# A change to a kernel

A Trainium2 kernel in raw Bass. Each change is traced through the code before it is run; then its result is given, and at the end why.

## The inputs

From the reference program:

~~~python
kernel_name = 'mk_recurrent_d1_jaxref_r4_a7c597'
~~~

The reference program's inputs, by name, type and shape:

~~~text
L0_attn_x: float32 [2, 1024, 1024]
L0_attn_wq: float32 [1024, 1024]
L0_attn_wk: float32 [1024, 256]
L0_attn_wv: float32 [1024, 256]
L0_attn_wo: float32 [1024, 1024]
L0_ffn_qweight_gu: uint32 [128, 5504]
L0_ffn_qzeros_gu: uint32 [8, 688]
L0_ffn_scales_gu: float32 [8, 5504]
L0_ffn_g_idx_gu: int32 [1024]
L0_ffn_qweight_down: uint32 [344, 1024]
L0_ffn_qzeros_down: uint32 [21, 128]
L0_ffn_scales_down: float32 [21, 1024]
L0_ffn_g_idx_down: int32 [2752]
~~~

## The kernel

This version passes the check below. Parts that the changes do not touch are left out, as marked.

~~~python
from contextlib import ExitStack
import numpy as np
import concourse.bass as bass
from concourse import mybir
ALU = mybir.AluOpType
ACT = mybir.ActivationFunctionType
AX_X = mybir.AxisListType.X
F32 = mybir.dt.float32
F16 = mybir.dt.float16
BF16 = mybir.dt.bfloat16
I32 = mybir.dt.int32
U32 = mybir.dt.uint32
P = 128
B, S, D = 2, 1024, 1024
T = B * S
TT = T // P
ST = S // P
KT = D // P
HEADS, KV, HD = 32, 8, 32
REP = HEADS // KV
GROUPS = B * KV
QKV = (HEADS + 2 * KV) * HD
# ... lines 23 to 29 stand in the diff
FULL = 1024
INTER = 2752
G_GU, G_D = 8, 21
NIB = 8
FTILES = (INTER + P - 1) // P
FLAST = INTER - (FTILES - 1) * P
CHUNK = 2
CHUNKS = FTILES // CHUNK
TC = T // BANK
W_SCALE = 64.0
H_SCALE = 1.0 / 16.0
MASKED = -1e30
def at(m, u, off, unroll=2):
    k = u + off
    return m + k // unroll, k % unroll
def inside(m, u, n, unroll=2):
    return not isinstance(m, int) or 0 <= unroll * m + u < n
def wait_alone(eng, sem, count, seen):
    eng.wait_ge(sem, count)
    eng.sem_inc(seen, 1)
def make_masks(pool, ident, identb, maskb, zeros_done, masks_done):
    pool.memset(ident[:, :], 1.0)
    pool.memset(identb[:, :], 1.0)
    pool.memset(maskb[:, :], 0.0).then_inc(zeros_done, 1)
    pool.wait_ge(zeros_done, 1)
    pool.affine_select(out=ident[:, :], in_=ident[:, :], pattern=[[-1, P]], compare_op=ALU.is_equal,
                       fill=0.0, base=0, channel_multiplier=1)
    pool.affine_select(out=identb[:, :], in_=identb[:, :], pattern=[[-1, P]], compare_op=ALU.is_equal,
                       fill=0.0, base=0, channel_multiplier=1)
    pool.affine_select(out=maskb[:, :], in_=maskb[:, :], pattern=[[-1, P]], compare_op=ALU.is_ge,
                       fill=MASKED, base=0, channel_multiplier=1).then_inc(masks_done, 1)
def project_qkv(nc, x, wq, wk, wv, rope, qk_d, v_d, xT, ident, identb, maskb):
    with ExitStack() as ctx:
        def sb(name, shape, dt):
            return ctx.enter_context(nc.sbuf_tensor(name, shape, dt))
        def sem(name):
            return ctx.enter_context(nc.semaphore(name))
        xin = sb("xin", [P, 2, D], F32)
        xn = sb("xn", [P, 2, D], F32)
        xh = sb("xh", [P, 2, D], F16)
        xl = sb("xl", [P, 2, D], F16)
        bn = sb("bn", [P, 2, 6], F32)
        mv = sb("mv", [P, 2, 2], F32)
        std = sb("std", [P, 2, 1], F32)
        rstd = sb("rstd", [P, 2, 1], F32)
        eps = sb("eps", [P, 1], F32)
        xTc = sb("xTc", [P, 2, 2, KT, P], F16)
        w_in = sb("w_in", [P, 2, QKV], F32)
        w = sb("w", [P, 2, KT, QKV], F16)
        cs = sb("cs", [P, TT, 2, HALF], F32)
# ... lines 80 to 86 stand in the diff
        w_loaded = [sem(f"w_loaded{i}") for i in range(2)]
        cs_loaded = sem("cs_loaded")
        whi_done = sem("whi_done")
        wlo_done = sem("wlo_done")
        zeros_done = sem("zeros_done")
        masks_done = sem("masks_done")
        ones_set = sem("ones_set")
# ... lines 94 to 102 left out
        xl_done = sem("xl_done")
        xh_turned = sem("xh_turned")
        xl_turned = sem("xl_turned")
        xTh_done = sem("xTh_done")
        xTl_done = sem("xTl_done")
        xT_kept = sem("xT_kept")
        qkv_done = sem("qkv_done")
# ... lines 110 to 115 stand in the diff
        stored = [sem(f"stored{i}") for i in range(2)]
        qk_v = qk_d.rearrange("b g p t c -> b t p g c")
        v_v = v_d.rearrange("b g p t c -> b t p g c")
        w_parts = [(wq.rearrange("(p s) n -> p s n", s=KT), 0, HEADS * HD),
                   (wk.rearrange("(p s) n -> p s n", s=KT), HEADS * HD, KV * HD),
                   (wv.rearrange("(p s) n -> p s n", s=KT), QK * HD, KV * HD)]
        x_v = x.rearrange("b (t p) d -> (b t) p d", p=P)
        block = ctx.enter_context(nc.Block())
        @block.sync
        def _(sp):
            def load_x(m, u):
                if not inside(m, u, TT):
                    return
                if not isinstance(m, int) or m >= 1:
# ... lines 130 to 135 left out
                if s >= 2:
                    sp.wait_ge(wlo_done, s - 1)
                for w_dram, c0, n in w_parts:
                    sp.dma_start(w_in[:, s % 2, c0:c0 + n], w_dram[:, s, :]).then_inc(w_loaded[s % 2], 16)
            load_x(1, 0)
            load_x(1, 1)
            def step(b, m, u, ahead):
# ... lines 143 to 149 stand in the diff
                sp.dma_start(qk_v[b, 2 * m + u, :, :, REP * STACK:],
                             stack[:, u, HEADS:QK, :]).then_inc(stored[u], 16)
                sp.dma_start(v_v[b, 2 * m + u], v[:, u, :, :]).then_inc(stored[u], 16)
            half = ST // 2
            with sp.Fori(0, half) as m:
                for u in range(2):
                    load_x(m + 2, u)
                    step(0, m, u, True)
            with sp.Fori(0, half - 2) as m:
                for u in range(2):
                    load_x(m + 2 + half, u)
                    step(1, m, u, True)
            for m in range(half - 2, half):
                for u in range(2):
                    step(1, m, u, False)
            for u in range(2):
# ... lines 166 to 172 stand in the diff
                    return
                n = 2 * m + u
                pool.wait_ge(xh_done, n + 1)
                if not isinstance(m, int) or m >= 1:
                    pool.wait_ge(xl_turned, n - 1)
                pool.tensor_tensor(xl[:, u, :], xn[:, u, :], xh[:, u, :], ALU.subtract).then_inc(xl_done, 1)
# ... lines 179 to 187 left out
            def dup(m, u):
# ... lines 189 to 192 left out
                pool.tensor_copy(stack[:, u, 0:HEADS, HD:2 * HD], stack[:, u, 0:HEADS, 0:HD])
                pool.tensor_copy(stack[:, u, HEADS:QK, 2 * HD:STACK],
                                 stack[:, u, HEADS:QK, 0:HD]).then_inc(dup_done, 1)
            def step(m, u):
                low(*at(m, u, 2))
                keep(*at(m, u, 1))
# ... lines 199 to 209 left out
        def _(act):
# ... lines 211 to 214 left out
            def norm(m, u):
# ... lines 216 to 220 left out
                if not isinstance(m, int) or m >= 1:
                    act.wait_ge(xh_turned, n - 1)
                    act.wait_ge(xl_done, n - 1)
                act.activation(xh[:, u, :], xn[:, u, :], ACT.Copy).then_inc(xh_done, 1)
            def turned(m, u):
# ... lines 226 to 229 left out
                if not isinstance(m, int) or m >= 1:
                    act.wait_ge(qkv_done, n - 1)
                    act.wait_ge(xT_kept, n - 1)
                act.activation(xTc[:, u, 0, :, :], tr_ps[0][:, :, :], ACT.Copy).then_inc(xTh_done, 1)
            def post(m, u):
# ... lines 235 to 238 left out
                if not isinstance(m, int) or m >= 1:
                    act.wait_ge(stored[u], 48 * m)
                act.activation(v[:, u, :, 0:HD],
                               qkv_ps[u][:, QK * HD:QKV].rearrange("p (h c) -> p h c", h=KV),
                               ACT.Copy, scale=1.0 / W_SCALE).then_inc(v_done, 1)
                act.wait_ge(rot_done, n + 1)
                act.activation(stack[:, u, :, 0:HD], rot[:, :, :, :].rearrange("p h c f -> p h (c f)"),
                               ACT.Copy).then_inc(hi_done, 1)
            def step(m, u):
                norm(*at(m, u, 2))
                turned(*at(m, u, 1))
                post(m, u)
            act.wait_ge(eps_set, 1)
            act.wait_ge(ones_set, 1)
            norm(0, 0)
            for s in range(KT):
                act.wait_ge(w_loaded[s % 2], 48 * (s // 2 + 1))
                act.activation(w[:, 0, s, :], w_in[:, s % 2, :], ACT.Copy, scale=W_SCALE).then_inc(whi_done, 1)
# ... lines 257 to 266 left out
        def _(dve):
            def norm(m, u):
# ... lines 269 to 272 left out
                for h in range(2):
                    last = dve.bn_stats(bn[:, h, :], xin[:, u, h * BANK:(h + 1) * BANK])
# ... lines 275 to 278 left out
                dve.reciprocal(rstd[:, u, :], std[:, u, :]).then_inc(rstd_done, 1)
                dve.wait_ge(rstd_done, n + 1)
                if not isinstance(m, int) or m >= 1:
                    dve.wait_ge(xl_done, n - 1)
                dve.tensor_scalar(xn[:, u, :], xin[:, u, :], mv[:, u, 0:1], rstd[:, u, :],
                                  ALU.subtract, ALU.mult).then_inc(xn_done, 1)
            def turned(m, u):
# ... lines 286 to 289 left out
                if not isinstance(m, int) or m >= 1:
                    dve.wait_ge(qkv_done, n - 1)
                    dve.wait_ge(xT_kept, n - 1)
                dve.tensor_copy(xTc[:, u, 1, :, :], tr_ps[1][:, :, :]).then_inc(xTl_done, 1)
            def post(m, u):
# ... lines 295 to 298 left out
                pairs = qkv_ps[u][:, 0:QK * HD].rearrange("p (h f c) -> p c h f", h=QK, c=2)
                trig = cs[:, bass.ds(n, 1), :, :].rearrange("p t c f -> p c t f")
                for k, (c, q) in enumerate([(0, 0), (1, 1), (0, 1), (1, 0)]):
                    last = dve.tensor_tensor(rot_t[:, k, :, :], pairs[:, c, :, :],
                                             trig[:, q, :, :].to_broadcast([P, QK, HALF]), ALU.mult)
                last.then_inc(mult_done, 1)
                dve.wait_ge(mult_done, n + 1)
                if not isinstance(m, int) or 2 * m + u >= 1:
                    dve.wait_ge(hi_done, n)
# ... lines 308 to 313 stand in the diff
                                  stack[:, u, 0:HEADS, 0:HD], ALU.subtract)
                dve.tensor_tensor(stack[:, u, HEADS:QK, HD:2 * HD], full[:, HEADS:QK, :],
                                  stack[:, u, HEADS:QK, 0:HD], ALU.subtract).then_inc(lo_done, 1)
            def step(m, u):
                norm(*at(m, u, 2))
                turned(*at(m, u, 1))
# ... lines 320 to 322 left out
            for s in range(KT):
                dve.wait_ge(whi_done, s + 1)
                dve.scalar_tensor_tensor(w[:, 1, s, :], w_in[:, s % 2, :], W_SCALE, w[:, 0, s, :],
                                         ALU.mult, ALU.subtract).then_inc(wlo_done, 1)
# ... lines 327 to 337 left out
        def _(pe):
            def turn(m, u):
# ... lines 340 to 342 left out
                for part, (src, done, free, out) in enumerate([(xh, xh_done, xTh_done, xh_turned),
                                                               (xl, xl_done, xTl_done, xl_turned)]):
                    pe.wait_ge(done, n + 1)
                    if not isinstance(m, int) or n >= 1:
                        pe.wait_ge(free, n)
                    cols = src[:, u, :].rearrange("p (d s) -> p s d", s=KT)
                    for s in range(KT):
                        last = pe.transpose(tr_ps[part][:, s, :], cols[:, s, :], ident[:, :])
                    last.then_inc(out, 1)
            def products(m, u):
                if not inside(m, u, TT):
                    return
                n = 2 * m + u
# ... lines 356 to 362 stand in the diff
                        for c in range(QKV // BANK):
                            cols = slice(c * BANK, (c + 1) * BANK)
                            last = pe.matmul(qkv_ps[u][:, cols], xTc[:, u, xp, s, :], w[:, wp, s, cols],
                                             start=(s == 0 and k == 0), stop=(s == KT - 1 and k == 2))
                last.then_inc(qkv_done, 1)
            pe.wait_ge(masks_done, 1)
# ... lines 369 to 371 left out
            for u in range(2):
                turn(*at(0, u, 1))
                products(0, u)
            with pe.Fori(1, TT // 2 - 1) as m:
                for u in range(2):
                    turn(*at(m, u, 1))
                    products(m, u)
            turn(TT // 2 - 1, 1)
            products(TT // 2 - 1, 0)
            products(TT // 2 - 1, 1)
# ... lines 382 to 403 stand in the diff
        ones_set = sem("ones_set_a")
        k_done = sem("k_done")
        q_done = sem("q_done")
        mx_ready = sem("mx_ready")
        mx_taken = sem("mx_taken")
        shift_turned = sem("shift_turned")
        shift_done = sem("shift_done")
        q_turned = sem("q_turned")
# ... lines 412 to 426 stand in the diff
            for r in range(-3, 0):
                step(*at(0, 0, r, R))
            for r in range(R):
                step(0, r)
            with eng.Fori(1, NH // R - 1) as m:
                for r in range(R):
                    step(m, r)
            for r in range(R + 1):
                step(*at(NH // R - 1, 0, r, R))
        @block.sync
        def _(sp):
# ... lines 438 to 440 left out
            def load_v(g, u):
                sp.dma_start(vn[:, u, :, :], v_d.rearrange("b g p t c -> (b g) p t c")[g]
                             ).then_inc(v_loaded[u], 16)
            def store(g, u):
                sp.wait_ge(o_done, REP * (g + 1))
# ... lines 446 to 450 left out
            with sp.Fori(0, GROUPS // 2 - 1) as m:
                for u in range(2):
                    g = 2 * m + u
                    sp.wait_ge(q_turned, REP * (g + 1))
                    load_qk(g + 2, u)
                    sp.wait_ge(o_ready, REP * (g + 1))
# ... lines 457 to 463 left out
        def _(pe):
            def turn(m, r):
                if not exists(m, r):
                    return
                h, u = head(m, r), r // REP
                if not isinstance(m, int) or h >= 1:
                    pe.wait_ge(q_done, h)
                if not isinstance(m, int) or h >= 2:
                    pe.wait_ge(shift_done, h - 1)
                if r % REP == 0:
                    pe.wait_ge(qk_loaded[u], 16 * (m + 1))
                    for t in range(ST):
                        last = pe.transpose(tr_ps[0:STACK, t * P:(t + 1) * P],
                                            qkn[:, u, t, REP * STACK:], ident[:, :])
                    last.then_inc(k_turned, 1)
                    pe.wait_ge(k_done, 2 * m + u + 1)
                q = r % REP
                for t in range(ST):
                    last = pe.transpose(tr_ps[0:STACK, t * P:(t + 1) * P],
                                        qkn[:, u, t, q * STACK:(q + 1) * STACK], ident[:, :])
                last.then_inc(q_turned, 1)
            def turn_shifts(m, r):
                if not exists(m, r):
                    return
                h = head(m, r)
                pe.wait_ge(mx_taken, ST * (h + 1))
                pe.wait_ge(q_done, min(h + 2, NH) if isinstance(m, int) else h + 2)
                for t in range(ST):
                    last = pe.transpose(tr_ps[STACK:STACK + 1, t * P:(t + 1) * P], shift[:, r % 2, t:t + 1],
                                        ident[:, :])
                last.then_inc(shift_turned, 1)
            def maxima(m, r, t):
                if not exists(m, r):
                    return
                h, u, q = head(m, r), r // REP, r % REP
# ... lines 499 to 511 stand in the diff
                    return
                h, u, q = head(m, r), r // REP, r % REP
                if t == 0:
                    pe.wait_ge(shift_done, h + 1)
                if not isinstance(m, int) or ST * h + t >= 2:
                    pe.wait_ge(exp_done, ST * h + t - 1)
# ... lines 518 to 538 stand in the diff
            def step(m, r):
                for t in range(ST):
                    scores(m, r, t)
                    if t == 0:
                        turn_shifts(*at(m, r, 1, R))
                    maxima(*at(m, r, 2, R), t)
                    if t == 3:
                        turn(*at(m, r, 3, R))
                    outputs(*at(m, r, -1, R), t)
            steps(pe, step)
        @block.scalar
        def _(act):
            def queries(m, r):
                if not exists(m, r):
                    return
                h, u = head(m, r), r // REP
                if r % REP == 0:
                    act.wait_ge(k_turned, 2 * m + u + 1)
                    if not isinstance(m, int) or m >= 1:
                        act.wait_ge(sc_ready, ST * (h - REP))
                    act.activation(kT[0:STACK, u, :], tr_ps[0:STACK, :], ACT.Copy).then_inc(k_done, 1)
                act.wait_ge(q_turned, h + 1)
                if not isinstance(m, int) or h >= REP:
                    act.wait_ge(sc_ready, ST * (h - REP + 1))
                act.activation(qT[0:STACK, r % REP, :], tr_ps[0:STACK, :], ACT.Copy).then_inc(q_done, 1)
            def exps(m, r, t):
                if not exists(m, r):
                    return
                h = head(m, r)
                act.wait_ge(sc_ready, ST * h + t + 1)
                if t == 0 and (not isinstance(m, int) or h >= 2):
# ... lines 570 to 591 stand in the diff
                h = head(m, r)
# ... lines 593 to 630 stand in the diff
            return ctx.enter_context(nc.sbuf_tensor(name, shape, dt))
        def sem(name):
            return ctx.enter_context(nc.semaphore(name))
        a = sb("a", [P, 2, D], F32)
        ah = sb("ah", [P, 2, D], F16)
        al = sb("al", [P, 2, D], F16)
        aT = sb("aT", [P, 2, 2, KT, P], F16)
        w_in = sb("wo_in", [P, 2, D], F32)
        w = sb("wo", [P, 2, KT, D], F16)
        s_out = sb("s_out", [P, 2, D], F32)
        out_ps = [ctx.enter_context(nc.psum_tensor(f"out_ps{i}", [P, FULL], F32)) for i in range(2)]
        tr_ps = [ctx.enter_context(nc.psum_tensor(f"tro_ps{i}", [P, KT, P], F16)) for i in range(2)]
# ... lines 643 to 658 left out
        block = ctx.enter_context(nc.Block())
        @block.sync
        def _(sp):
            def load(b, m, u, wait):
                n = b * ST + 2 * m + u
                if wait:
                    sp.wait_ge(al_done, n - 1)
                sp.dma_start(a[:, u, :].rearrange("p (g c) -> p g c", g=KV), o_v[b, 2 * m + u]
# ... lines 667 to 673 left out
            with sp.Fori(1, ST // 2) as m:
                load(0, m, 0, True)
                load(0, m, 1, True)
            with sp.Fori(0, ST // 2) as m:
# ... lines 678 to 688 left out
        def _(act):
            def high(m, u):
# ... lines 691 to 694 left out
                if not isinstance(m, int) or m >= 1:
                    act.wait_ge(ah_turned, n - 1)
                    act.wait_ge(al_done, n - 1)
                act.activation(ah[:, u, :], a[:, u, :], ACT.Copy).then_inc(ah_done, 1)
            def turned(m, u):
# ... lines 700 to 703 left out
                if not isinstance(m, int) or m >= 1:
                    act.wait_ge(out_ready, n - 1)
                act.activation(aT[:, u, 0, :, :], tr_ps[0][:, :, :], ACT.Copy).then_inc(aTh_done, 1)
            def post(m, u):
# ... lines 708 to 711 left out
                if not isinstance(m, int) or m >= 1:
                    act.wait_ge(stored[u], 16 * m)
                act.activation(s_out[:, u, :], out_ps[u][:, :], ACT.Copy, scale=1.0 / W_SCALE
                               ).then_inc(out_done, 1)
            def step(m, u):
                high(*at(m, u, 2))
                turned(*at(m, u, 1))
                post(m, u)
            high(0, 0)
            for s in range(KT):
                act.wait_ge(w_loaded[s % 2], 16 * (s // 2 + 1))
                act.activation(w[:, 0, s, :], w_in[:, s % 2, :], ACT.Copy, scale=W_SCALE).then_inc(whi_done, 1)
# ... lines 724 to 732 left out
        def _(dve):
            def low(m, u):
                if not inside(m, u, TT):
                    return
                n = 2 * m + u
                dve.wait_ge(ah_done, n + 1)
                if not isinstance(m, int) or m >= 1:
                    dve.wait_ge(al_turned, n - 1)
                dve.tensor_tensor(al[:, u, :], a[:, u, :], ah[:, u, :], ALU.subtract).then_inc(al_done, 1)
            def turned(m, u):
# ... lines 743 to 746 left out
                if not isinstance(m, int) or m >= 1:
                    dve.wait_ge(out_ready, n - 1)
                dve.tensor_copy(aT[:, u, 1, :, :], tr_ps[1][:, :, :]).then_inc(aTl_done, 1)
            def step(m, u):
                low(*at(m, u, 2))
                turned(*at(m, u, 1))
            low(0, 0)
            for s in range(KT):
                dve.wait_ge(whi_done, s + 1)
                dve.scalar_tensor_tensor(w[:, 1, s, :], w_in[:, s % 2, :], W_SCALE, w[:, 0, s, :],
                                         ALU.mult, ALU.subtract).then_inc(wlo_done, 1)
# ... lines 758 to 766 left out
        def _(pe):
            def turn(m, u):
# ... lines 769 to 771 left out
                for part, (src, done, free, out) in enumerate([(ah, ah_done, aTh_done, ah_turned),
                                                               (al, al_done, aTl_done, al_turned)]):
                    pe.wait_ge(done, n + 1)
                    if not isinstance(m, int) or n >= 1:
                        pe.wait_ge(free, n)
                    for s in range(KT):
                        last = pe.transpose(tr_ps[part][:, s, :], src[:, u, s * P:(s + 1) * P], ident[:, :])
                    last.then_inc(out, 1)
            def products(m, u):
# ... lines 781 to 783 left out
                if not isinstance(m, int) or m >= 1:
                    pe.wait_ge(out_done, n - 1)
                for s in range(KT):
                    for k, (xp, wp) in enumerate([(0, 0), (0, 1), (1, 0)]):
                        for c in range(D // BANK):
                            cols = slice(c * BANK, (c + 1) * BANK)
# ... lines 790 to 795 left out
            for u in range(2):
                turn(*at(0, u, 1))
                products(0, u)
            with pe.Fori(1, TT // 2 - 1) as m:
                for u in range(2):
                    turn(*at(m, u, 1))
# ... lines 802 to 805 left out
def quant_tables(nc, scales_gu, zeros_gu, scales_d, zeros_d, g_idx_gu, lanes, sc_d, z_d, scd, zd, sel_gu):
    PIECE = 1376
    WORDS = PIECE // NIB
    R_GU, R_D = 64 + G_GU, 64 + G_D
    with ExitStack() as ctx:
        def sb(name, shape, dt):
            return ctx.enter_context(nc.sbuf_tensor(name, shape, dt))
        def sem(name):
            return ctx.enter_context(nc.semaphore(name))
        sc = sb("tb_sc", [R_D, 2, PIECE], F32)
        rest = sb("tb_rest", [R_D, PIECE], F32)
        hi = sb("tb_hi", [R_D, 2, PIECE], BF16)
        mid = sb("tb_mid", [R_D, PIECE], BF16)
        lo = sb("tb_lo", [R_D, PIECE], BF16)
# ... lines 820 to 833 left out
        def store(sp, n):
            sp.wait_ge(built, n + 1)
            c = slice(n * PIECE, (n + 1) * PIECE)
            sp.dma_start(sc_d[:, c], hi[0:R_GU, n % 2, :]).then_inc(stored[n % 2], 16)
            sp.dma_start(z_d[:, c], zt[0:R_GU, n % 2, :]).then_inc(stored[n % 2], 16)
        block = ctx.enter_context(nc.Block())
        @block.sync
        def _(sp):
# ... lines 842 to 844 left out
            for n, (s_ap, z_ap, g, cols) in enumerate(pieces):
# ... lines 846 to 856 left out
        def _(dve):
# ... lines 858 to 866 left out
            link(dve.tensor_scalar(idf[:, 0, :], idx[:, :], 0.0, float(G_GU), ALU.is_lt, ALU.mult))
            link(dve.tensor_tensor(idf[:, 1, :], idf[:, 0, :], idx[:, :], ALU.add))
            link(dve.tensor_scalar(idf[:, 0, :], idf[:, 1, :], 0.0, float(G_GU - 1), ALU.max, ALU.min))
            link(dve.tensor_scalar(sel_gu[0:R_GU, :], idf[:, 0, :], lanes[0:R_GU, 0:1], None, ALU.is_equal))
            for n, (_, _, g, cols) in enumerate(pieces):
# ... lines 872 to 877 left out
                hi_t = scd[0:rows, 0:cols] if last else hi[0:rows, u, 0:cols]
# ... lines 879 to 894 left out
                dve.tensor_copy(rest[0:1, 0:1], rest[0:1, 0:1]).then_inc(built, 1)
def feed_forward(nc, x, qw_gu, qw_d, g_idx_d, lanes, sc_d, z_d, scd, zd, sel_gu, xT, s_d, out):
    R_GU, R_D = 64 + G_GU, 64 + G_D
# ... lines 898 to 900 left out
    with ExitStack() as ctx:
        def sb(name, shape, dt):
            return ctx.enter_context(nc.sbuf_tensor(name, shape, dt))
        def sem(name):
            return ctx.enter_context(nc.semaphore(name))
# ... lines 906 to 1020 left out
        def _(pe):
            def rebuild(j, u, place):
                if place is None:
                    return
                kind, k = place
                if kind == "g":
# ... lines 1027 to 1030 left out
                    if not isinstance(n, int) or n >= 1:
# ... lines 1032 to 1037 left out
                else:
# ... lines 1039 to 1042 left out
                    for src, dst in ((zd, z_ps), (scd, s_ps)):
                        last = pe.matmul(dst[0:w, :], sel[:, u, 0:w], src[0:R_D, k * BANK:(k + 1) * BANK],
                                         start=True, stop=True)
                last.then_inc(zs_ready, 1)
            def gate_up(j, u):
                w = width(j)
                for t in range(TC):
# ... lines 1050 to 1053 left out
                    if not isinstance(j, int) or e >= 2:
                        pe.wait_ge(h_done, e - 1)
                    for s in range(KT):
                        if s % (KT // 2) == 0:
                            rebuild(j, u, places(j)[2 * t + s // (KT // 2)])
                        for k, (wp, xp) in enumerate([(0, 0), (0, 1), (1, 0)]):
                            for g, ps in ((0, gate_ps), (1, up_ps)):
                                last = pe.matmul(ps[t % 2][0:w, :], wg[:, u, wp, s, g * w:(g + 1) * w],
                                                 xT[:, xp, s, t * BANK:(t + 1) * BANK],
                                                 start=(s == 0 and k == 0), stop=(s == KT - 1 and k == 2))
                    last.then_inc(gu_ready, 1)
            def down(c):
# ... lines 1066 to 1068 left out
                for t in range(TT):
# ... lines 1070 to 1072 left out
                    for n in range(2):
                        i = DN * c + 2 * t + n
                        if not isinstance(c, int) or i >= 2:
                            pe.wait_ge(dn_taken, i - 1)
                        for e in range(CHUNK):
                            w = width(CHUNK * c + e)
                            for k, (hp, wp) in enumerate([(0, 0), (0, 1), (1, 0)]):
                                last = pe.matmul(dn_ps[n][:, :], hT[0:w, hp, e, t * P:(t + 1) * P],
                                                 wd[0:w, wp, e, n * BANK:(n + 1) * BANK],
# ... lines 1082 to 1096 left out
        def _(dve):
            def select(j, u):
                w = width(j)
                steps = [lambda: dve.tensor_scalar(idf[:, 0, 0:w], idx[:, u, 0:w], 0.0, float(G_D),
                                                   ALU.is_lt, ALU.mult),
                         lambda: dve.tensor_tensor(idf[:, 1, 0:w], idf[:, 0, 0:w], idx[:, u, 0:w], ALU.add),
# ... lines 1103 to 1105 left out
                for k, op in enumerate(steps):
# ... lines 1107 to 1110 left out
            def rebuild(j, u, place):
                if place is None:
                    return
                kind, k = place
                if kind == "g":
                    n, w, s_u = first_round(j + 1, "g") + k, width(j + 1), 1 - u
                    p, view = P, [slice(b * 2 * P, b * 2 * P + 2 * w) for b in range(2)]
# ... lines 1118 to 1123 left out
                    if w == P:
                        view = [slice(0, BANK)]
                else:
                    n, p, view = first_round(j, "d") + k, width(j), [slice(0, BANK)]
# ... lines 1128 to 1133 left out
                for v in view:
                    last = dve.tensor_tensor(dif[0:p, v], nib[0:p, v], z_ps[0:p, v], ALU.subtract)
                last.then_inc(dif_done, 1)
                dve.wait_ge(dif_done, n + 1)
                if not isinstance(n, int) or n >= 2:
                    dve.wait_ge(wlo_done, n - 1)
                for v in view:
                    last = dve.tensor_tensor(wf[0:p, k % 2, v], dif[0:p, v], s_ps[0:p, v], ALU.mult)
                last.then_inc(wf_done, 1)
            def gated(j, t):
                w, e = width(j), TC * j + t
                dve.wait_ge(silu_done, e + 1)
                dve.scalar_tensor_tensor(h[0:w, t % 2, :], up_ps[t % 2][0:w, :], H_SCALE / W_SCALE,
                                         h[0:w, t % 2, :], ALU.mult, ALU.mult).then_inc(h_done, 1)
# ... lines 1148 to 1153 left out
            def add(c, t, n):
                i = DN * c + 2 * t + n
                cols = slice(n * BANK, (n + 1) * BANK)
                dve.wait_ge(dn_ready, i + 1)
                dve.tensor_tensor(acc[:, t, cols], acc[:, t, cols], dn_ps[n][:, :], ALU.add).then_inc(dn_taken, 1)
            def weigh(k):
                t, n, u = k // 2, k % 2, k % 2
                cols = slice(n * BANK, (n + 1) * BANK)
                dve.wait_ge(g_done, k + 1)
                dve.wait_ge(xs_loaded[u], 32 * (k // 2 + 1))
                dve.tensor_tensor(acc[:, t, cols], acc[:, t, cols], s_in[:, u, :], ALU.mult).then_inc(prod_done, 1)
# ... lines 1165 to 1169 left out
            for k in range(DN):
                add(0, k // 2, k % 2)
            with dve.Fori(1, CHUNKS - 1) as c:
# ... lines 1173 to 1175 left out
                for k in range(DN):
                    add(c, k // 2, k % 2)
# ... lines 1178 to 1180 left out
            for k in range(DN + 2):
                if k < DN:
                    add(CHUNKS - 1, k // 2, k % 2)
# ... lines 1184 to 1186 left out
        def _(act):
            def high(j, u, place):
                if place is None:
                    return
                kind, k = place
                if kind == "g":
                    n, w = first_round(j + 1, "g") + k, width(j + 1)
                    act.wait_ge(wf_done, n + 1)
                    act.activation(wg[:, 1 - u, 0, 2 * k:2 * k + 2, 0:2 * w],
                                   wf[:, k % 2, :].rearrange("p (s f) -> p s f", s=2)[:, :, 0:2 * w],
                                   ACT.Copy).then_inc(whi_done, 1)
                else:
                    n, w = first_round(j, "d") + k, width(j)
                    act.wait_ge(wf_done, n + 1)
                    act.activation(wd[0:w, 0, u, k * BANK:(k + 1) * BANK], wf[0:w, k % 2, :],
                                   ACT.Copy).then_inc(whi_done, 1)
            def gated(j, u, t):
                w, e = width(j), TC * j + t
                act.wait_ge(gu_ready, e + 1)
                if not isinstance(e, int) or e >= 2:
                    act.wait_ge(hlo_done, e - 1)
                act.activation(h[0:w, t % 2, :], gate_ps[t % 2][0:w, :], ACT.Silu, scale=1.0 / W_SCALE
                               ).then_inc(silu_done, 1)
                act.wait_ge(h_done, e + 1)
                act.activation(hT[0:w, 0, u, t * BANK:(t + 1) * BANK], h[0:w, t % 2, :], ACT.Copy
# ... lines 1212 to 1226 left out
            for k in range(DN):
                t, n = k // 2, k % 2
                cols = slice(n * BANK, (n + 1) * BANK)
                act.wait_ge(dn_taken, DN * (CHUNKS - 1) + k + 1)
                act.activation(acc[:, t, cols], acc[:, t, cols], ACT.Silu, scale=1.0 / (W_SCALE * H_SCALE)
                               ).then_inc(g_done, 1)
        @block.gpsimd
        def _(pool):
            def low(j, u, place):
                if place is None:
                    return
                kind, k = place
                if kind == "g":
                    n, w = first_round(j + 1, "g") + k, width(j + 1)
                    s = slice(2 * k, 2 * k + 2)
                    pool.wait_ge(whi_done, n + 1)
                    pool.tensor_tensor(wg[:, 1 - u, 1, s, 0:2 * w],
                                       wf[:, k % 2, :].rearrange("p (s f) -> p s f", s=2)[:, :, 0:2 * w],
                                       wg[:, 1 - u, 0, s, 0:2 * w], ALU.subtract).then_inc(wlo_done, 1)
                else:
                    n, w = first_round(j, "d") + k, width(j)
                    cols = slice(k * BANK, (k + 1) * BANK)
                    pool.wait_ge(whi_done, n + 1)
                    pool.tensor_tensor(wd[0:w, 1, u, cols], wf[0:w, k % 2, :], wd[0:w, 0, u, cols],
                                       ALU.subtract).then_inc(wlo_done, 1)
            def gated(j, u, t):
                w, e = width(j), TC * j + t
                cols = slice(t * BANK, (t + 1) * BANK)
                pool.wait_ge(hhi_done, e + 1)
                pool.tensor_tensor(hT[0:w, 1, u, cols], h[0:w, t % 2, :], hT[0:w, 0, u, cols],
                                   ALU.subtract).then_inc(hlo_done, 1)
            def tile(j, u):
                for t in range(TC):
                    for half in range(2):
                        low(j, u, places(j)[2 * t + half])
                    gated(j, u, t)
            pool.memset(acc[:, :, :], 0.0).then_inc(acc_zeroed, 1)
            for k in range(ROUNDS):
                low(-1, 1, ("g", k))
# ... lines 1266 to 1270 left out
            for u in range(2):
                tile(CHUNK * (CHUNKS - 1) + u, u)
            for k in range(DN):
                t, n, u = k // 2, k % 2, k % 2
                cols = slice(n * BANK, (n + 1) * BANK)
                pool.wait_ge(prod_done, k + 1)
# ... lines 1277 to 1283 stand in the diff
    z_d = nc.dram_tensor("zero_scratch", (64 + G_GU, 2 * INTER), BF16, kind="Internal").ap()
    with ExitStack() as ctx:
        def sb(name, shape, dt):
            return ctx.enter_context(nc.sbuf_tensor(name, shape, dt))
        xT = sb("xT", [P, 2, KT, T], F16)
        ident = sb("ident", [P, P], F16)
        with ExitStack() as attn:
            identb = attn.enter_context(nc.sbuf_tensor("identb", [P, P], BF16))
            maskb = attn.enter_context(nc.sbuf_tensor("maskb", [P, P], BF16))
            project_qkv(nc, x, wq, wk, wv, rope, qk_d, v_d, xT, ident, identb, maskb)
            attend(nc, qk_d, v_d, o_d, ident, identb, maskb)
# ... lines 1295 to 1299 left out
        with nc.semaphore("lanes_loaded") as lanes_loaded, nc.Block() as block:
# ... lines 1301 to 1306 left out
def rope_table():
    f32 = np.float32
    freqs = (f32(1.0) / np.power(f32(THETA), np.arange(0, HD, 2, dtype=f32) / f32(HD))).astype(f32)
    ang = np.outer(np.arange(S, dtype=f32), freqs).astype(f32)
    both = np.stack([np.cos(ang), np.sin(ang)], axis=1).astype(f32) / f32(W_SCALE)
    both = np.tile(both.reshape(ST, P, 2, HALF), (B, 1, 1, 1))
# ... lines 1313 to 1316 left out
def kernel(L0_attn_x, L0_attn_wq, L0_attn_wk, L0_attn_wv, L0_attn_wo, L0_ffn_qweight_gu, L0_ffn_qzeros_gu,
# ... lines 1318 to 1327 left out
    for name, a in given.items():
        a = np.ascontiguousarray(a)
        arrays[f"in_{name}"] = a
        args.append(nc.dram_tensor(f"in_{name}", a.shape, mybir.dt.from_np(a.dtype), kind="ExternalInput").ap())
    out = nc.dram_tensor("out", (B, S, D), F32, kind="ExternalOutput").ap()
# ... lines 1333 to 1335 left out
~~~

## The check

Each version is built for the chip and then run in the instruction-level simulator with its race detector on. The run must end, and the outputs must be finite and agree with the reference within bounds. A version can fail by a data race, a semaphore race, a deadlock, NaN or inf, wrong values, a read of memory that it has not written, or a refusal by the build. The simulator fills memory that was never written with NaN and refuses most reads of bytes that still belong to an earlier tile.

## Change 1, to the kernel above

~~~diff
--- before.py
+++ after.py
@@ -23,7 +23,8 @@
 QK = HEADS + KV
 HALF = HD // 2
 STACK = 3 * HD
-VW = HD + 1
+VH = HD + 1
+VW = VH + HD
 EPS = 1e-5
 THETA = 10000.0
 BANK = 512
@@ -80,7 +81,7 @@
         rot_t = sb("rot_t", [P, 4, QK, HALF], F32)
         rot = sb("rot", [P, QK, 2, HALF], F32)
         stack = sb("stack", [P, 2, QK, STACK], F16)
-        v = sb("v", [P, 2, KV, VW], F32)
+        v = sb("v", [P, 2, KV, VW], F16)
         qkv_ps = [ctx.enter_context(nc.psum_tensor(f"qkv_ps{i}", [P, QKV], F32)) for i in range(2)]
         tr_ps = [ctx.enter_context(nc.psum_tensor(f"tr_ps{i}", [P, KT, P], F16)) for i in range(2)]
         x_loaded = [sem(f"x_loaded{i}") for i in range(2)]
@@ -110,6 +111,7 @@
         mult_done = sem("mult_done")
         rot_done = sem("rot_done")
         v_done = sem("v_done")
+        vlo_done = sem("vlo_done")
         hi_done = sem("hi_done")
         dup_done = sem("dup_done")
         lo_done = sem("lo_done")
@@ -143,7 +145,7 @@
                 n = b * ST + 2 * m + u
                 sp.wait_ge(lo_done, n + 1)
                 sp.wait_ge(dup_done, n + 1)
-                sp.wait_ge(v_done, n + 1)
+                sp.wait_ge(vlo_done, n + 1)
                 sp.dma_start(qk_v[b, 2 * m + u, :, :, 0:REP * STACK],
                              stack[:, u, 0:HEADS, :].rearrange("p (g r) c -> p g (r c)", r=REP)
                              ).then_inc(stored[u], 16)
@@ -166,7 +168,7 @@
                 sp.wait_ge(stored[u], 16 * 3 * TT // 2)
         @block.gpsimd
         def _(pool):
-            pool.memset(v[:, :, :, HD:VW], 1.0).then_inc(ones_set, 1)
+            pool.memset(v[:, :, :, HD:VH], 1.0).then_inc(ones_set, 1)
             make_masks(pool, ident, identb, maskb, zeros_done, masks_done)
             def low(m, u):
                 if not inside(m, u, TT):
@@ -308,6 +310,11 @@
                 dve.tensor_tensor(rot[:, :, 0, :], rot_t[:, 0, :, :], rot_t[:, 1, :, :], ALU.subtract)
                 dve.tensor_tensor(rot[:, :, 1, :], rot_t[:, 2, :, :], rot_t[:, 3, :, :],
                                   ALU.add).then_inc(rot_done, 1)
+                dve.wait_ge(v_done, n + 1)
+                dve.scalar_tensor_tensor(v[:, u, :, VH:VW],
+                                         qkv_ps[u][:, QK * HD:QKV].rearrange("p (h c) -> p h c", h=KV),
+                                         1.0 / W_SCALE, v[:, u, :, 0:HD], ALU.mult, ALU.subtract
+                                         ).then_inc(vlo_done, 1)
                 dve.wait_ge(hi_done, n + 1)
                 full = rot[:, :, :, :].rearrange("p h c f -> p h (c f)")
                 dve.tensor_tensor(stack[:, u, 0:HEADS, 2 * HD:STACK], full[:, 0:HEADS, :],
@@ -356,7 +363,7 @@
                 pe.wait_ge(xTh_done, n + 1)
                 pe.wait_ge(xTl_done, n + 1)
                 if not isinstance(m, int) or m >= 1:
-                    pe.wait_ge(v_done, n - 1)
+                    pe.wait_ge(vlo_done, n - 1)
                     pe.wait_ge(mult_done, n - 1)
                 for s in range(KT):
                     for k, (xp, wp) in enumerate([(0, 0), (0, 1), (1, 0)]):
@@ -382,22 +389,27 @@
 def attend(nc, qk_d, v_d, o_d, ident, identb, maskb):
     NH = B * HEADS
     R = 2 * REP
+    POOL_TILES = [0, 1, 2, 4, 5]
+    DVE_TILES = [3, 6, 7]
     with ExitStack() as ctx:
         def sb(name, shape, dt):
             return ctx.enter_context(nc.sbuf_tensor(name, shape, dt))
         def sem(name):
             return ctx.enter_context(nc.semaphore(name))
         qkn = sb("qkn", [P, 2, ST, (REP + 1) * STACK], F16)
-        vn = sb("vn", [P, 2, ST, VW], F32)
+        vn = sb("vn", [P, 2, ST, VW], F16)
         qT = sb("qT", [P, REP, S], F16)
         kT = sb("kT", [P, 2, S], F16)
         probs = sb("probs", [P, 2, ST, S], F32)
+        p_hi = probs[:, :, :, :].bitcast(BF16).rearrange("p u t (s c) -> p u t s c", c=2)[:, :, :, :, 1]
+        p_lo = sb("p_lo", [P, 2, ST, S], F16)
         shift = sb("shift", [P, 2, ST], F16)
         rsum = sb("rsum", [P, ST], F32)
+        o_lo = sb("o_lo", [P, BANK // VW, HD], F32)
         o = sb("o", [P, 2, ST, REP * HD], F32)
         sc_ps = [ctx.enter_context(nc.psum_tensor(f"sc_ps{i}", [P, FULL], F32)) for i in range(2)]
         mx_ps = ctx.enter_context(nc.psum_tensor("mx_ps", [P, FULL], F32))
-        o_ps = ctx.enter_context(nc.psum_tensor("o_ps", [P, ST, VW + 1], F32))
+        o_ps = ctx.enter_context(nc.psum_tensor("o_ps", [P, BANK], F32))
         tr_ps = ctx.enter_context(nc.psum_tensor("tr_ps", [P, S], F16))
         qk_loaded = [sem(f"qk_loaded{i}") for i in range(2)]
         v_loaded = [sem(f"v_loaded{i}") for i in range(2)]
@@ -412,15 +424,27 @@
         k_turned = sem("k_turned")
         sc_ready = sem("sc_ready")
         exp_done = sem("exp_done")
-        exp_seen = sem("exp_seen")
-        masked = sem("masked")
+        lo_pool = sem("lo_pool")
+        lo_dve = sem("lo_dve")
         o_ready = sem("o_ready")
         rsum_done = sem("rsum_done")
+        o_added = sem("o_added")
         o_done = sem("o_done")
         o_stored = [sem(f"o_stored{i}") for i in range(2)]
         block = ctx.enter_context(nc.Block())
         def head(m, r):
             return R * m + r
+        def lows(eng, tiles, done):
+            def run(m, r):
+                if not exists(m, r):
+                    return
+                for n, t in enumerate(tiles):
+                    eng.wait_ge(exp_done, ST * head(m, r) + t + 1)
+                    if n == 0 and (not isinstance(m, int) or head(m, r) >= 2):
+                        eng.wait_ge(o_ready, head(m, r) - 1)
+                    eng.tensor_tensor(p_lo[:, r % 2, t, t * P:], probs[:, r % 2, t, t * P:],
+                                      p_hi[:, r % 2, t, t * P:], ALU.subtract).then_inc(done, 1)
+            return run
         def exists(m, r):
             return inside(m, r, NH, R)
         def steps(eng, step):
@@ -499,13 +523,16 @@
                 if t == 0:
                     pe.wait_ge(q_done, h + 1)
                     pe.wait_ge(k_done, 2 * m + u + 1)
-                if not isinstance(m, int) or h or t:
-                    pe.wait_ge(mx_taken, ST * h + t)
-                for c in range(0, (t + 1) * P, BANK):
-                    e = min(c + BANK, (t + 1) * P)
-                    pe.matmul(mx_ps[:, c:e], qT[0:STACK, q, t * P:(t + 1) * P], kT[0:STACK, u, c:e],
-                              start=True, stop=(e < (t + 1) * P))
-                pe.matmul(mx_ps[:, t * P:(t + 1) * P], identb[:, :], maskb[:, :],
+                w = (t + 1) * P
+                b = t % 2 * BANK if w <= BANK else 0
+                before = ST * h + (t if w > BANK else max(t - 1, 0))
+                if not isinstance(before, int) or before >= 1:
+                    pe.wait_ge(mx_taken, before)
+                for c in range(0, w, BANK):
+                    e = min(c + BANK, w)
+                    pe.matmul(mx_ps[:, b + c:b + e], qT[0:STACK, q, t * P:(t + 1) * P], kT[0:STACK, u, c:e],
+                              start=True, stop=(e < w))
+                pe.matmul(mx_ps[:, b + t * P:b + w], identb[:, :], maskb[:, :],
                           start=False, stop=True).then_inc(mx_ready, 1)
             def scores(m, r, t):
                 if not exists(m, r):
@@ -518,21 +545,32 @@
                 for c in range(t * P // BANK * BANK, S, BANK):
                     b = max(c, t * P)
                     last = pe.matmul(sc_ps[t % 2][:, b:c + BANK], kT[0:STACK + 1, u, t * P:(t + 1) * P],
-                                     qT[0:STACK + 1, q, b:c + BANK], start=True, stop=True)
+                                     qT[0:STACK + 1, q, b:c + BANK], start=True, stop=(b > t * P))
+                    if b == t * P:
+                        last = pe.matmul(sc_ps[t % 2][:, b:b + P], maskb[:, :], identb[:, :],
+                                         start=False, stop=True)
                 last.then_inc(sc_ready, 1)
             def outputs(m, r, t):
                 if not exists(m, r):
                     return
-                h, u = head(m, r), r // REP
+                h, u, q = head(m, r), r // REP, slice(t * P, (t + 1) * P)
                 if t == 0:
-                    pe.wait_ge(masked, h + 1)
                     if r % REP == 0:
                         pe.wait_ge(v_loaded[u], 16 * (m + 1))
+                    pe.wait_ge(lo_pool, len(POOL_TILES) * (h + 1))
+                    pe.wait_ge(lo_dve, len(DVE_TILES) * (h + 1))
                     if not isinstance(m, int) or h >= 1:
                         pe.wait_ge(o_done, h)
+                c = t * VW
+                wide = c + VW <= BANK
                 for k in range(t + 1):
-                    last = pe.matmul(o_ps[:, t, 0:VW], probs[:, r % 2, k, t * P:(t + 1) * P], vn[:, u, k, :],
-                                     start=(k == 0), stop=(k == t))
+                    hi, lo = p_hi[:, r % 2, k, q], p_lo[:, r % 2, k, q]
+                    if wide:
+                        pe.matmul(o_ps[:, c:c + VW], hi, vn[:, u, k, :], start=(k == 0), stop=False)
+                    else:
+                        pe.matmul(o_ps[:, c:c + VH], hi, vn[:, u, k, 0:VH], start=(k == 0), stop=False)
+                        pe.matmul(o_ps[:, c:c + HD], hi, vn[:, u, k, VH:VW], start=False, stop=False)
+                    last = pe.matmul(o_ps[:, c:c + VH], lo, vn[:, u, k, 0:VH], start=False, stop=(k == t))
                 if t == ST - 1:
                     last.then_inc(o_ready, 1)
             pe.wait_ge(ones_set, 1)
@@ -570,22 +608,24 @@
                     act.wait_ge(o_ready, h - 1)
                 act.activation(probs[:, r % 2, t, t * P:], sc_ps[t % 2][:, t * P:], ACT.Exp,
                                scale=float(1.0 / np.sqrt(HD))).then_inc(exp_done, 1)
+            def shifts(m, r):
+                if not exists(m, r):
+                    return
+                h = head(m, r)
+                act.wait_ge(shift_turned, h + 1)
+                act.activation(qT[STACK:STACK + 1, r % REP, :], tr_ps[STACK:STACK + 1, :], ACT.Copy
+                               ).then_inc(shift_done, 1)
             def step(m, r):
                 for t in range(ST):
                     exps(m, r, t)
+                    if t == 0:
+                        shifts(*at(m, r, 1, R))
                     if t == 3:
                         queries(*at(m, r, 3, R))
             steps(act, step)
         @block.vector
         def _(dve):
             dve.memset(kT[STACK:STACK + 1, :, :], 1.0).then_inc(ones_set, 1)
-            def shifts(m, r):
-                if not exists(m, r):
-                    return
-                h = head(m, r)
-                dve.wait_ge(shift_turned, h + 1)
-                dve.tensor_copy(qT[STACK:STACK + 1, r % REP, :], tr_ps[STACK:STACK + 1, :]
-                                ).then_inc(shift_done, 1)
             def maxima(m, r, t):
                 if not exists(m, r):
                     return
@@ -593,38 +633,42 @@
                 dve.wait_ge(mx_ready, ST * h + t + 1)
                 if t == 0 and (not isinstance(m, int) or h >= 2):
                     dve.wait_ge(shift_turned, h - 1)
-                dve.tensor_reduce(shift[:, r % 2, t:t + 1], mx_ps[:, 0:(t + 1) * P], AX_X, ALU.max,
+                w = (t + 1) * P
+                b = t % 2 * BANK if w <= BANK else 0
+                dve.tensor_reduce(shift[:, r % 2, t:t + 1], mx_ps[:, b:b + w], AX_X, ALU.max,
                                   negate=True).then_inc(mx_taken, 1)
             def normalise(m, r):
                 if not exists(m, r):
                     return
                 h, u, q = head(m, r), r // REP, r % REP
+                wide = BANK // VW
+                sums = o_ps[:, 0:wide * VW].rearrange("p (t c) -> p t c", c=VW)
+                rest = o_ps[:, wide * VW:wide * VW + VH]
                 dve.wait_ge(o_ready, h + 1)
-                dve.reciprocal(rsum[:, :], o_ps[:, :, HD]).then_inc(rsum_done, 1)
-                dve.wait_ge(rsum_done, h + 1)
                 if q == 0 and (not isinstance(m, int) or m >= 1):
                     dve.wait_ge(o_stored[u], 16 * m)
-                dve.tensor_tensor(o[:, u, :, q * HD:(q + 1) * HD], o_ps[:, :, 0:HD],
-                                  rsum[:, :].unsqueeze(2).to_broadcast([P, ST, HD]), ALU.mult).then_inc(o_done, 1)
+                o_q = o[:, u, :, q * HD:(q + 1) * HD]
+                dve.reciprocal(rsum[:, 0:wide], sums[:, :, HD])
+                dve.reciprocal(rsum[:, wide:ST], rest[:, HD:VH]).then_inc(rsum_done, 1)
+                dve.tensor_copy(o_lo[:, :, :], sums[:, :, VH:VW]).then_inc(o_added, 1)
+                dve.wait_ge(o_added, 2 * h + 1)
+                dve.tensor_tensor(o_lo[:, :, :], sums[:, :, 0:HD], o_lo[:, :, :], ALU.add).then_inc(o_added, 1)
+                dve.wait_ge(rsum_done, h + 1)
+                dve.tensor_scalar(o_q[:, wide, :], rest[:, 0:HD], rsum[:, wide:ST], None, ALU.mult)
+                dve.wait_ge(o_added, 2 * h + 2)
+                dve.tensor_tensor(o_q[:, 0:wide, :], o_lo[:, :, :],
+                                  rsum[:, 0:wide].unsqueeze(2).to_broadcast([P, wide, HD]), ALU.mult
+                                  ).then_inc(o_done, 1)
+            low = lows(dve, DVE_TILES, lo_dve)
             def step(m, r):
-                shifts(*at(m, r, 1, R))
                 for t in range(ST):
                     maxima(*at(m, r, 2, R), t)
+                low(m, r)
                 normalise(*at(m, r, -1, R))
             steps(dve, step)
         @block.gpsimd
         def _(pool):
-            def causal(m, r):
-                if not exists(m, r):
-                    return
-                h = head(m, r)
-                wait_alone(pool, exp_done, ST * (h + 1), exp_seen)
-                for t in range(ST):
-                    blk = probs[:, r % 2, t, t * P:(t + 1) * P]
-                    last = pool.affine_select(out=blk, in_=blk, pattern=[[1, P]], compare_op=ALU.is_ge,
-                                              fill=0.0, base=0, channel_multiplier=-1)
-                last.then_inc(masked, 1)
-            steps(pool, causal)
+            steps(pool, lows(pool, POOL_TILES, lo_pool))
 def project_out(nc, o_d, wo, s_d, ident):
     with ExitStack() as ctx:
         def sb(name, shape, dt):
@@ -1277,7 +1321,7 @@
                 pool.tensor_tensor(acc[:, t, cols], acc[:, t, cols], x_in[:, u, :], ALU.add).then_inc(sum_done, 1)
 def build(nc, x, wq, wk, wv, wo, qw_gu, qz_gu, sc_gu, gi_gu, qw_d, qz_d, sc_dn, gi_d, rope, lanes_in, out):
     qk_d = nc.dram_tensor("qk_scratch", (B, KV, P, ST, (REP + 1) * STACK), F16, kind="Internal").ap()
-    v_d = nc.dram_tensor("v_scratch", (B, KV, P, ST, VW), F32, kind="Internal").ap()
+    v_d = nc.dram_tensor("v_scratch", (B, KV, P, ST, VW), F16, kind="Internal").ap()
     o_d = nc.dram_tensor("o_scratch", (B, KV, P, ST, REP * HD), F32, kind="Internal").ap()
     s_d = nc.dram_tensor("s_scratch", (T, D), F32, kind="Internal").ap()
     sc_d = nc.dram_tensor("scale_scratch", (64 + G_GU, 2 * INTER), BF16, kind="Internal").ap()
~~~

### Trace

1. The hunks in order.
 - VH=33, VW=65.
 - `v` becomes F16 [P,2,8,65]; `vlo_done` is added.
 - The sync store and the PE `products` wait on `vlo_done` in place of `v_done`.
 - The ones memset covers column 32 only.
 - DVE `post` gains a `scalar_tensor_tensor` into columns 33:65.
 - In `attend`: F16 `vn`, a BF16 view `p_hi` of `probs`, new `p_lo` and `o_lo`, `o_ps` as one [P,512] bank, `lo_pool`, `lo_dve`, `o_added`, and `lows`.
 - PE `maxima` alternates banks for t<4.
 - `scores` adds the mask by matmul; `outputs` uses hi/lo products.
 - `shifts` moves from DVE to ACT; `normalise` is rewritten; Pool's `causal` becomes `lows`.
 - `v_d` becomes F16.

2. Low half of v. ACT writes `v[:, u, :, 0:HD]` and increments `v_done`, then waits on `rot_done`. DVE increments `rot_done` before `dve.wait_ge(v_done, n + 1)`, so there is no cycle. The new op takes one PSUM input (columns 1280:1536) and one SBUF input, which is legal. Does ACT touch that PSUM bank at the same time? ACT's own v read has completed by `v_done`, and it next reads `rot` in SBUF. PE rewrites `qkv_ps[u]` only after `vlo_done >= n-1`, i.e. tile n-2 is finished, and `vlo_done` implies `v_done`.

3. Store of v. The WAR against the DMA of tile n-2 is covered by ACT's `stored[u]` wait at 48*m, which the `v_done` chain carries to DVE. The DMA count per slot is not changed by the printed lines. Columns 0:32 come from ACT, 32 from the memset (ACT waits on `ones_set`), 33:65 from DVE. All 65 are written before `sp.wait_ge(vlo_done, n + 1)` passes. `v`, `v_d` and `vn` agree in dtype and in width 65.

4. Space in `attend`, bytes per partition: qkn 15360, vn 2080, qT 8192, kT 4096, probs 65536, p_lo 32768, shift and rsum 64, o_lo 896, o 8192, xT 65536, ident/identb/maskb 768. The sum is 203488 against about 212992 usable, about 9 KiB spare. PSUM: 4+2+1+1 = 8 banks, exactly full.

5. PE `maxima` banks, head h.
 - t=0 uses bank 0 and waits 8h; t=1 uses bank 1 and also waits 8h. Both cover tile 7 of the previous head.
 - t=2 reuses bank 0 at 8h+1 (t=0 taken); t=3 reuses bank 1 at 8h+2.
 - t=4 has w=640, spans both banks, and waits 8h+4. t=7 waits 8h+7.
 At h=0, t=0 and 1, `before` is 0 and no wait is needed. DVE computes the same `b` and reads `b:b+w`, which the scores matmul wrote in full. The mask lands on `b+t*P:b+w`, inside columns just written. These reads close.

6. Mask in `scores`. `maskb[p,j]` is -1e30 where j>p. `maskb.T @ identb` gives partition j, column p: masked where key exceeds query, which is right for the key-by-query layout. For t=1, the chunk 128:512 starts with stop False, 128:256 gets the mask with start False on set bits, then 512:1024 starts in another bank. For t=4, c=512=b and the mask follows. `last` is the final matmul either way. Exp of about -1.8e29 is 0, so no infinity arises.

7. `p_hi` takes 16-bit element 1 of each F32 word, the upper half, so it is a truncated BF16; its 2-byte offset meets the element alignment stated by the Trainium skill's SBUF page. `p_lo` is the remainder in F16, below about 2^-7 for p near 1. Together with v_hi and v_lo, only lo·v_lo and rounding are lost. Is BF16 stationary with F16 moving legal? Both are 2-byte types, and the Trainium skill makes LDWEIGHTS a separate instruction; it does not mention a ban on this mix. Some build risk remains here.

8. Order on `probs` and `p_lo`. Pool has tiles 0,1,2,4,5 and DVE has 3,6,7: all eight, once each. Each waits for `exp_done >= 8h+t+1`. `outputs(h)` waits for 5(h+1) and 3(h+1), so every exp and every low is behind it. Rewriting slot h%2 waits for `o_ready >= h-1`, i.e. outputs(h-2) complete; later tiles follow on the same engine. ACT's rewrite of `probs` has the same wait, and outputs(h-2) itself followed all lows of h-2. For k<=t the columns t*P onward lie inside the written `k*P:` range.

9. `o_ps`. Tile t starts at 65t: t=6 ends at 455; t=7 would end at 520, so it uses 455:488 and a second matmul into 455:487. All eight groups share one bank. Does a later start destroy an earlier tile? The Trainium skill's PSUM page says `first_mm` clears bits over the bank, not data, and groups here run one after another, each finished before the next k=0. Within t=1, hi at k=0 sets 65 columns, lo adds to 33, and k=1 adds to both. In tiles 0 to 6 no matmul with stop=True addresses the 32 v_lo columns; that page reports no observable effect of `last_mm` on hardware.

10. `normalise`. `sums` is [P,7,65] over 0:455 and `rest` is 455:488; the denominators are columns 32 and 487. `o_lo` is copied (o_added 2h+1), added to the PSUM part (2h+2), then scaled; each reader waits for the right value, and `rsum_done` precedes both uses of `rsum`. The add has one PSUM input. For t=7 the v_lo part is already accumulated. Reuse of `o_lo` and `rsum` at h+1 follows `o_ready`, which follows `o_done` of h. PE overwrites `o_ps` after `o_done >= h`, incremented by the last op in DVE's strict FIFO.

11. ACT `shifts`. In step s ACT runs exps(s,0), shifts(s+1), exps(s,1..3), queries(s+3). PE runs scores(s,0), turn_shifts(s+1), then later turn(s+3). turn_shifts needs maxima(s+1), which DVE did in step s-1, and queries(s+2), from ACT's step s-1. turn(s+3) waits for `shift_done >= s+2`, i.e. shifts(s+1), so PE never writes `tr_ps` while ACT reads row 96. Row 96 of slot (s+1)%4 was last read by scores(s-3), before this transpose in PE order. In the prologue, step -1 turns shifts(0) after maxima(0) of step -2 and queries(1), needing `q_done >= 2`: met.

12. Cycle through the DVE. Step s is maxima(s+2), low(s), normalise(s-1). PE's outputs(s-1,0) needs low(s-1) and normalise(s-2), both in DVE step s-1. low(s) needs exps(s,7), hence PE scores(s,7), which sits behind maxima(s+2,6), taken earlier by DVE. normalise(s-1) needs only outputs(s-1,7). The extra ninth epilogue step covers outputs and normalise of head 63. No cycle appears.

13. The removed `causal` took `exp_seen` and `masked` with it; no printed line still waits on either. The load gates on `o_ready` and the store gate on `o_done` keep one increment per head.

14. No fault was found. The riskiest new access is the hi product reading `probs` through `p_hi`, ordered by `pe.wait_ge(lo_pool, ...)` and `pe.wait_ge(lo_dve, ...)`. What remains is the acceptance of the mixed BF16/F16 matmul. The forecast is a pass.

Verdict before the run: it passes the check (chance of passing: 80 in 100).

### Result

The version passed the check.

## Why change 1 passed

A near version read memory that it had not written, or went out of bounds:

~~~text
RuntimeError: Attempt to read data for psum tensor mx_ps (id: 7) accessed memory that's potentially conflicting with
  - qkv_ps1 (line 85, 
~~~

From that version to this one:

~~~diff
--- before.py
+++ after.py
@@ -634,5 +634,7 @@
                 if t == 0 and (not isinstance(m, int) or h >= 2):
                     dve.wait_ge(shift_turned, h - 1)
-                dve.tensor_reduce(shift[:, r % 2, t:t + 1], mx_ps[:, 0:(t + 1) * P], AX_X, ALU.max,
+                w = (t + 1) * P
+                b = t % 2 * BANK if w <= BANK else 0
+                dve.tensor_reduce(shift[:, r % 2, t:t + 1], mx_ps[:, b:b + w], AX_X, ALU.max,
                                   negate=True).then_inc(mx_taken, 1)
             def normalise(m, r):
~~~

The riskiest edit is splitting `maxima` over two banks. PE picks `b = t % 2 * BANK if w <= BANK else 0` and writes `b:b+w`. DVE must read the same columns, and `mx_ps[:, b:b + w]` does.

The near version kept `mx_ps[:, 0:(t + 1) * P]` on DVE. At h=0, t=0, PE writes 0:128. At t=1 it writes 512:768, yet DVE would read 0:256, so 128:256 need not yet have been written by `attend`. The message says a read of `mx_ps` met bytes that may still belong to `qkv_ps1`, an earlier tensor in that PSUM. The likely read is t=1 of head 0, because the message names no tile. The rule, that most reads of bytes still belonging to an earlier tensor are refused, comes from the check and its message.

The waits would have broken too. t=2 rewrites bank 0 after `before = 8h+1`, which covers only t=0's read. A t=1 read of bank 0 would be unordered with it (not run). The t=3 read would be ordered, since t=4 waits for `8h + 4`, but at head 0 it would take in columns 384:512, which `attend` has not written by then. With matching `b`, t=0 and t=2 share bank 0, t=1 and t=3 share bank 1, and from t=4 (w=640) each tile waits for its predecessor, `8h + t`.

On a chip. No chip run of this version is shown, and a pass in the simulator leaves that open.

The trace in hindsight. Step 5 decided it: it ran the banks and `before` values for t=0 to 4 and 7, and closed on "DVE computes the same `b` and reads `b:b+w`", the very line in which the near version differs. Recounted, its waits 8h, 8h, 8h+1, 8h+2, 8h+4 and 8h+7 hold. One clause is too strong: step 12 says that normalise(s-1) "needs only outputs(s-1,7)", but for `q == 0` it also waits on `o_stored[u]`; that wait is for the store of an earlier group, so the step's conclusion of no cycle stands. The pass settles the doubt of step 7 for the build and the simulator: the BF16 stationary with F16 moving operand is accepted. Step 14 ranked the `p_hi` read as riskiest; the run shows only that the `mx_ps` read was a place where a near version broke. Step 3's unchanged store count and step 13's remaining waits rest on the printed lines only.

To carry over. When a PSUM buffer is split so that successive tiles alternate banks, check that the reader computes the same offset as the writer for every tile, and that each wait before a rewrite covers the last read of that bank.
